# A change to a kernel

A Trainium2 kernel in raw Bass. Each change is traced through the code before it is run; then its result is given, and at the end why.

## The inputs

From the reference program:

~~~python
kernel_name = 'mk_lm_tower_d1_tok_ids512_r4_b9d835'
~~~

The reference program's inputs, by name, type and shape:

~~~text
x: int32 [16, 256]
L0_tok_emb_2: float32 [25000, 128]
L0_tok_emb_3: float32 [25000, 128]
L0_tok_emb_4: float32 [25000, 128]
L0_tok_proj_w: float32 [128, 384]
L0_tok_proj_b: float32 [128]
L0_attn_Wqkv: float32 [384, 128]
L0_attn_gamma: float32 [384]
L0_attn_beta: float32 [384]
L0_attn_Wproj: float32 [128, 128]
L0_attn_bproj: float32 [128]
L0_ffn_Wgate: float32 [128, 32]
L0_ffn_bgate: float32 [32]
L0_ffn_Wg: float32 [32, 128, 256]
L0_ffn_bg: float32 [32, 256]
L0_ffn_Wu: float32 [32, 128, 256]
L0_ffn_bu: float32 [32, 256]
L0_ffn_Wd: float32 [32, 256, 128]
L0_ffn_bd: float32 [32, 128]
~~~

## The kernel

This version passes the check below. Parts that the changes do not touch are left out, as marked.

~~~python
from contextlib import ExitStack
import concourse.bass as bass
from concourse import mybir
F32 = mybir.dt.float32
BF16 = mybir.dt.bfloat16
I16 = mybir.dt.int16
I32 = mybir.dt.int32
U32 = mybir.dt.uint32
ALU = mybir.AluOpType
ACT = mybir.ActivationFunctionType
AX = mybir.AxisListType.X
P = 128
B, S = 16, 256
NTOK = B * S
TPB = S // P
NT = NTOK // P
C = 128
NG = 3
VOCAB = 64
HASHED = 25000
HALO = 2
EPS = 1e-5
CAP = 4.0
HALF_UP = 2.0 ** -22
NE = 32
TOPK = 2
EPR = NE // B
FF = 256
FC = FF // P
REGION = NTOK + P
ROW = C + 4
NPAIR = TOPK * NTOK
NTILE = 96
NO_PAIR = 2.0 ** 30
ROUNDS = 4
RR = 4
BIG = 1.5 * 2.0 ** 23
FG = 4
NFG = NT // FG
FILL = (1, 2, 8, 10)
KEEP = (2, 1)
def live(b, n=B):
    return not isinstance(b, int) or 0 <= b < n
def last_gather(s):
    return isinstance(s, int) and s == B - 1
def upto(b, n=B):
    return min(b, n) if isinstance(b, int) else b
def after(eng, sem, count):
    if not isinstance(count, int) or count > 0:
        eng.wait_ge(sem, count)
def hold(eng, sem, count):
    if not isinstance(count, int) or count > 0:
        eng.wait_ge(sem, count)
        eng.nop(nofuse=True)
def steps(eng, first, steady, pairs, unroll, last, step):
    for b in range(first, steady):
        step(b, b % unroll)
    with eng.Fori(0, pairs) as i:
        for u in range(unroll):
            step(unroll * i + (steady + u), (steady + u) % unroll)
    for b in range(steady + pairs * unroll, last + 1):
        step(b, b % unroll)
def build(nc, x, emb, proj_w, proj_b, Wqkv, gamma, beta, Wproj, bproj, Wgate, bgate,
          Wg, bg, Wu, bu, Wd, bd, out):
    ctx = ExitStack()
    with ctx:
        def sb(name, shape, dt):
            return ctx.enter_context(nc.sbuf_tensor(name, shape, dt))
        sems = {}
        def sem(name):
            if name not in sems:
                sems[name] = ctx.enter_context(nc.semaphore(name))
            return sems[name]
        regions = nc.dram_tensor("regions", [NE * REGION, ROW], F32, kind="Internal").ap()
        results = nc.dram_tensor("results", [NPAIR, C], F32, kind="Internal").ap()
        ident = sb("ident", [P, P], F32)
        identb = sb("identb", [P, P], BF16)
        before = sb("before", [P, P], F32)
# ... lines 79 to 111 left out
        col3 = sb("col3", [P, 2, 3], BF16)
        rest_c = sb("rest_c", [P, 2, 2], F32)
        bp3 = sb("bp3", [3, C], BF16)
# ... lines 115 to 124 left out
        gramsT_mem = sb("gramsT_mem", [P, 2 * NG * S], F32)
# ... lines 126 to 153 left out
        att_mem = sb("att_mem", [P, 2 * ROUNDS * 4 * S], BF16)
        att = att_mem[:, :].rearrange("p (v r i a n) -> p v r i a n", v=2, r=ROUNDS, i=2, a=2)
        o_bias = sb("o_bias", [P, 2], F32)
        oi = sb("oi", [P, 2, S], I16)
# ... lines 158 to 161 left out
        lg = sb("lg", [P, TPB, NE + 8], F32)
        lg_all = sb("lg_all", [P, NT, NE + 8], F32)
        topi = sb("topi", [P, TPB, 8], U32)
        topf = sb("topf", [P, TPB, TOPK], F32)
        chosen = sb("chosen", [P, 2, TPB, TOPK, NE], F32)
        picks = sb("picks", [P, 2, TPB, NE], BF16)
        seen = sb("seen", [P, 2, TPB, NE], BF16)
        placed = sb("placed", [P, TPB, TOPK, NE], F32)
        slot = sb("slot", [P, RR, TPB * TOPK], U32)
        wgu = sb("wgu", [P, NE, 2 * FF], F32)
        wd = sb("wd", [P, NE, FC, C], F32)
        bias_f = sb("bias_f", [NE, 2 * FF + C], F32)
        bias3 = sb("bias3", [3 * NE, 2 * FF + C], BF16)
        sel3 = sb("sel3", [3 * NE, NE], BF16)
        total = sb("total", [P, NE], BF16)
        count = sb("count", [P, NE], F32)
        ntile_i = sb("ntile_i", [P, NE], I16)
        ntile = sb("ntile", [P, NE], F32)
        upto_t = sb("upto_t", [P, NE], F32)
        prev_t = sb("prev_t", [P, NE], F32)
        origin = sb("origin", [P, NE], F32)
        passed = sb("passed", [P, NE], F32)
        owner = sb("owner", [P, NE], F32)
        mapc = sb("mapc", [P, 2], F32)
        mapf = sb("mapf", [P, 2], F32)
        tmap = sb("tmap", [1, 2 * P], I32)
        den = sb("den", [P, NT], F32)
        e2 = sb("e2", [P, NT], F32)
        w12 = sb("w12", [P, TOPK, NT], F32)
        XR = 8
        YR = 4
        pair_i = sb("pair_i", [P, XR, 1], U32)
        xg = grams_mem[:, 0:XR * ROW].rearrange("p (r c) -> p r c", r=XR)
        tile_e = grams_mem[:, XR * ROW:XR * ROW + P]
        yy = row_mem[:, 0:YR * C].rearrange("p (r c) -> p r c", r=YR)
        xgT = row_mem[:, YR * C:YR * C + 2 * P].rearrange("p (r c) -> p r c", r=2)
        sg, hh, hhT = [gramsT_mem[:, i * 2 * FF:(i + 1) * 2 * FF] for i in range(3)]
        sg = sg.rearrange("p (r n) -> p r n", r=2)
        hh = hh.rearrange("p (r n) -> p r n", r=2)
        hhT = hhT.rearrange("p (r c n) -> p r c n", r=2, c=FC)
        y_fin = wgu[:, 0:NPAIR * C // P // (2 * FF), :].rearrange("p e n -> p (e n)")\
            .rearrange("p (g t k c) -> p g t k c", g=NFG, k=TOPK, t=FG)
        late = att_mem[:, :].bitcast(F32)
        e_all = late[:, 0:NT * NE].rearrange("p (t e) -> p t e", e=NE)
        spare = NT * NE
        bias_r = late[0:NE, spare:spare + 2 * FF + C]
        spare = 2 * (spare + 2 * FF + C)
        bias_m = att_mem[0:NE, spare:spare + 2 * FF + C]
        bank = [ctx.enter_context(nc.psum_tensor(f"bank{i}", [P, 512], F32)) for i in range(8)]
        def rows_sent(b, w):
            return 16 * TPB * TOPK * (b - w) // RR if isinstance(b, int) else 16 * TPB * TOPK // RR * (b - w)
        block = ctx.enter_context(nc.Block())
        @block.sync
        def _(sp):
            xr = x.rearrange("b (t p) -> (b t) p", p=P)
            sp.wait_ge(sem("tok_clear"), 1)
            sp.dma_start(tok_i[:, HALO:HALO + P], xr).then_inc(sem("tok_in"), 16)
            sp.dma_start(tok_i[1:NT, 0:HALO], xr[0:NT - 1, P - HALO:P]).then_inc(sem("tok_in"), 16)
            sp.dma_start(tok_i[0:NT - 1, HALO + P:], xr[1:NT, 0:2]).then_inc(sem("tok_in"), 16)
            sp.dma_start(wemb[:, :], proj_w).then_inc(sem("wemb_in"), 16)
            sp.dma_start(projb_bc[:, :], proj_b.rearrange("(a n) -> a n", a=1).to_broadcast([P, C]))\
                .then_inc(sem("projb_in"), 16)
            sp.dma_start(wqkv[:, :, :], Wqkv.rearrange("(g p) c -> p g c", p=P)).then_inc(sem("wattn_in"), 16)
            sp.dma_start(wproj[:, :], Wproj).then_inc(sem("wattn_in"), 16)
            sp.dma_start(rows7[0:3, :], gamma.rearrange("(g p) -> g p", p=P)).then_inc(sem("wattn_in"), 16)
            sp.dma_start(rows7[3:6, :], beta.rearrange("(g p) -> g p", p=P)).then_inc(sem("wattn_in"), 16)
            sp.dma_start(rows7[6:7, :], bproj.rearrange("(a p) -> a p", a=1)).then_inc(sem("wattn_in"), 16)
            sp.dma_start(wgate[:, :], Wgate).then_inc(sem("wgate_in"), 16)
            sp.dma_start(bgate_bc[:, :], bgate.rearrange("(a n) -> a n", a=1).to_broadcast([P, NE]))\
                .then_inc(sem("wgate_in"), 16)
            sp.dma_start(bias_f[:, 0:FF], bg).then_inc(sem("bias_in"), 16)
            sp.dma_start(bias_f[:, FF:2 * FF], bu).then_inc(sem("bias_in"), 16)
            sp.dma_start(bias_f[:, 2 * FF:], bd).then_inc(sem("bias_in"), 16)
            with sp.Fori(0, B) as b:
                sp.wait_ge(sem("grams_used"), b + 1)
                e = b * EPR
                sp.dma_start(wgu[:, bass.ds(e, EPR), 0:FF], Wg[bass.ds(e, EPR)].rearrange("e h i -> h e i"))\
                    .then_inc(sem("experts_in"), 16)
                sp.dma_start(wgu[:, bass.ds(e, EPR), FF:], Wu[bass.ds(e, EPR)].rearrange("e h i -> h e i"))\
                    .then_inc(sem("experts_in"), 16)
                sp.dma_start(wd[:, bass.ds(e, EPR)], Wd[bass.ds(e, EPR)].rearrange("e (c p) h -> p e c h", p=P))\
                    .then_inc(sem("experts_in"), 16)
            sp.wait_ge(sem("pad_made"), 1)
            sp.dma_start(regions.rearrange("(e r) c -> r e c", e=NE)[0:P],
                         pad_row[:, :].rearrange("p (a c) -> p a c", a=1).to_broadcast([P, NE, ROW]))\
                .then_inc(sem("pads_in"), 16)
            sp.wait_ge(sem("map_made"), 1)
            for w in range(RR):
                sp.wait_ge(sem(f"rows_sent{w}"), 16 * TPB * TOPK * B // RR)
            def load_tile(j, u):
                start = sp.value_load(tmap[0:1, bass.ds(P + j, 1)], min_val=0, max_val=NE * REGION - P)
                after(sp, sem("x_turned"), j - XR + 1)
                after(sp, sem("pair_kept"), j - XR + 1)
                sp.dma_start(xg[:, u, :], regions[bass.ds(start, P), :]).then_inc(sem(f"x_in{u}"), 16)
            steps(sp, 0, 8, 11, XR, NTILE - 1, load_tile)
            for u in range(XR):
                sp.wait_ge(sem(f"y_sent{u}"), 16 * NTILE // XR)
            res = results.rearrange("(t p k) c -> p t k c", k=TOPK, p=P)
            for g in range(NFG):
                sp.dma_start(y_fin[:, g], res[:, g * FG:(g + 1) * FG]).then_inc(sem(f"fin_in{g}"), 16)
        @block.gpsimd
        def _(pool):
            pool.memset(tok_i[:, :], 0).then_inc(sem("tok_clear"), 1)
            pool.memset(ident[:, :], 0.0).then_inc(sem("pool_c"), 1)
            pool.memset(before[:, :], 0.0).then_inc(sem("pool_c"), 1)
            pool.memset(pad_row[:, :], 0.0).then_inc(sem("pool_c"), 1)
# ... lines 268 to 274 left out
            pool.iota(number[:, :], pattern=[[TOPK * P, NT]], base=0, channel_multiplier=TOPK,
                      allow_small_or_imprecise_dtypes=True).then_inc(sem("iotas"), 1)
            pool.iota(iota_e[:, :], pattern=[[1, NE]], base=0, channel_multiplier=0,
                      allow_small_or_imprecise_dtypes=True).then_inc(sem("iotas"), 1)
            pool.iota(region0[:, :], pattern=[[REGION, NE]], base=P, channel_multiplier=0,
                      allow_small_or_imprecise_dtypes=True).then_inc(sem("iotas"), 1)
            pool.wait_ge(sem("ids_made"), 1)
            def gather(b, u):
                hold(pool, sem(f"grams_in{u}"), 16 * TPB * NG * ((b - u) // 2) if isinstance(b, int)
                      else 8 * TPB * NG * (b - u))
                pool.tensor_copy(id_ring[:, u, :].rearrange("p (t n) -> p t n", n=NG),
                                 ids[:, bass.ds(b * TPB, TPB), :]).then_inc(sem("ids_staged"), 1)
                hold(pool, sem("ids_staged"), b + 1)
                hold(pool, sem("grams_used"), b - 1)
# ... lines 289 to 296 left out
            def dispatch(s, u):
# ... lines 298 to 313 left out
                if live(b):
                    hold(pool, sem("top_made"), b + 1)
                    pool.tensor_copy(lg_all[:, bass.ds(b * TPB, TPB), :], lg[:, :, :]).then_inc(sem("lg_kept"), 1)
                b, w = s - 5, (u - 5) % RR
                if live(b):
# ... lines 319 to 325 left out
            def collect(j, u):
                hold(pool, sem("y_made"), j + 1)
                pool.indirect_dma_start(
                    results, bass.IndirectOffsetOnAxis(ap=pair_i[:, u, :], axis=0), yy[:, u % YR, :], None,
                    bounds_check=NPAIR - 1, oob_is_err=False).then_inc(sem(f"y_sent{u}"), 16)
            steps(pool, 0, 4, 11, XR, NTILE - 1, collect)
        @block.tensor
        def _(pe):
            pe.wait_ge(sem("ident_made"), 1)
            pe.wait_ge(sem("hashed"), 1)
            for n in range(NG):
                last = pe.transpose(bank[0][:, n * NT:(n + 1) * NT], hsh[:, n, 1:], ident[0:NT, 0:NT])
            last.then_inc(sem("ids_turned"), 1)
            pe.wait_ge(sem("wemb_in"), 16)
            for n in range(NG):
                last = pe.transpose(bank[1][:, n * C:(n + 1) * C], wemb[:, n * C:(n + 1) * C], ident[:, :])
            last.then_inc(sem("wemb_turned"), 1)
            pe.wait_ge(sem("wattn_in"), 80)
            for g in range(3):
                pe.transpose(bank[2][:, g * C:(g + 1) * C], wqkv[:, g, :], ident[:, :])
            pe.transpose(bank[3][:, 0:C], wproj[:, :], ident[:, :])
            pe.transpose(bank[3][:, C:C + 7], rows7[:, :], ident[0:7, 0:7]).then_inc(sem("wattn_turned"), 1)
            pe.wait_ge(sem("identb_made"), 1)
            pe.wait_ge(sem("bp_split"), 1)
            pe.transpose(bank[4][0:3, 0:C // 2].bitcast(BF16), col3[:, 0, :], identb[:, :]).then_inc(sem("bp_turned"), 1)
            pe.wait_ge(sem("setup_done"), 1)
            def turn(s, u):
                b, v = s, u
                if live(b):
                    pe.wait_ge(sem(f"grams_in{v}"), 8 * TPB * NG * (b - v) + 16 * TPB * NG)
                    after(pe, sem("gramsT_a"), b - 1)
                    after(pe, sem("gramsT_b"), b - 1)
                    for n in range(NG):
                        for t in range(TPB):
                            dst = bank[2 * v + n // 2][:, (n % 2) * S + t * P:(n % 2) * S + (t + 1) * P]
                            last = pe.transpose(dst, grams[:, v, t, n, :], ident[:, :])
                    last.then_inc(sem("grams_used"), 1)
            def embed(s, u):
                if not last_gather(s):
                    turn(s, u)
                b, v = s - 1, 1 - u
# ... lines 367 to 389 left out
            def keep_clock(n, to=5):
                for _ in range(n):
                    pe.matmul(bank[to][:, :], onesb[:, :], xsT[:, 0:512], start=True, stop=True)
            pe.wait_ge(sem("mean_made"), 1)
            pe.transpose(bank[0][0:1, 0:P], gn[:, C:C + 1], ident[:, :]).then_inc(sem("mean_turned"), 1)
            keep_clock(FILL[0])
            pe.wait_ge(sem("mrow_made"), 1)
            pe.matmul(bank[1][:, 0:C], mrow[:, :], mrow[:, :], start=True, stop=True).then_inc(sem("mm_made"), 1)
            for g in range(3):
                last = pe.matmul(bank[3][:, g:g + 1], wT[:, g * C:(g + 1) * C], gn[:, C:C + 1], start=True, stop=True)
            pe.wait_ge(sem("cov_made"), 1)
            pe.matmul(bank[2][:, 0:3 * C], cov[:, :], wT[:, :], start=True, stop=True).then_inc(sem("covw"), 1)
            keep_clock(FILL[1])
            pe.wait_ge(sem("wtc_made"), 1)
# ... lines 404 to 408 left out
            pe.transpose(bank[0][:, 0:C], wv[:, :], ident[:, :])
            pe.transpose(bank[1][0:3, 0:C // 2].bitcast(BF16), col3[:, 1, :], identb[:, :]).then_inc(sem("wv_turned"), 1)
            keep_clock(FILL[3])
            pe.wait_ge(sem("vT_made"), 1)
            def scores(b, v, q):
                c, i = q // 2, q % 2
                if q == 0:
                    pe.wait_ge(sem("qk_made"), b + 1)
                for half in range(2):
                    after(pe, sem(f"att_made{half}"), 4 * b + (q - 1))
                    g = half * (P // 2)
                    for par in range(2):
                        last = pe.matmul(bank[2 * half + i][:, par * S:(par + 1) * S],
                                         kT[g:g + P // 2, v, c * P:(c + 1) * P], qh[g:g + P // 2, v, 2 * i + par, :],
                                         start=True, stop=True)
                    last.then_inc(sem(f"scored{half}"), 1)
            def attend(s, u):
# ... lines 426 to 500 left out
                if live(b):
                    after(pe, sem("v_read"), b)
                    after(pe, sem("h2_made"), b - 2)
                    for t in range(TPB):
                        for part in range(3):
                            pe.matmul(bank[5][:, t * C:(t + 1) * C], xsT[:, bass.ds(b * S + t * P, P)],
                                      vT3[:, part, :], start=(part == 0), stop=False)
                        last = pe.matmul(bank[5][:, t * C:(t + 1) * C], onesb[0:3, :], bv3[:, :], start=False, stop=True)
                    last.then_inc(sem("v_out"), 1)
            steps(pe, -1, 5, 2, 4, B + 4, attend)
            pe.wait_ge(sem("total_made"), 1)
            pe.matmul(bank[0][:, 0:NE], onesb[:, :], total[:, :], start=True, stop=True).then_inc(sem("counted"), 1)
            pe.wait_ge(sem("map_cols"), 1)
            for i in range(2):
                pe.matmul(bank[1][0:1, i * P:(i + 1) * P], mapf[:, i:i + 1], ident[:, :], start=True, stop=True)
            pe.matmul(bank[1][:, 2 * P:3 * P], mapf[:, 0:1].to_broadcast([P, P]), ident[:, :], start=True, stop=True)\
                .then_inc(sem("map_turned"), 1)
            pe.wait_ge(sem("map_made"), 1)
            pe.wait_ge(sem("bias3_made"), 1)
            pe.wait_ge(sem("experts_in"), 16 * 3 * B)
            pe.wait_ge(sem("slot_read"), B)
            TURN0 = 3
            expert = {}
            earlier = [pe.alloc_register(f"earlier{k}") for k in range(2)]
            def expert_tile(j, u):
                if live(j, NTILE):
                    expert[u] = e = pe.value_load(tmap[0:1, bass.ds(j, 1)], min_val=0, max_val=NE - 1)
                    pe.wait_ge(sem("xgT_made"), j + 1)
                    after(pe, sem("hh_made"), j - 1)
                    gu = bank[u % 2]
                    pe.matmul(gu[:, 0:2 * FF], sel3[:, bass.ds(e, 1)].to_broadcast([3 * NE, P]),
                              bias3[:, 0:2 * FF], start=True, stop=False)
                    pe.matmul(gu[:, 0:2 * FF], xgT[:, u % 2, :],
                              wgu[:, bass.ds(e, 1), :].rearrange("p a n -> p (a n)"), start=False, stop=True)\
                        .then_inc(sem("gu_out"), 1)
                i = j - 2
                if live(i, NTILE):
                    w = u % 2
                    if isinstance(j, int):
                        e = pe.value_load(tmap[0:1, bass.ds(i, 1)], min_val=0, max_val=NE - 1)
                    else:
                        e = bass.RuntimeValue.of_register_unchecked(earlier[k], min_val=0, max_val=NE - 1) if (k := (u - TURN0) % XR) < 2 else expert[(u - 2) % XR]
                    pe.wait_ge(sem("hhT_made"), i + 1)
                    after(pe, sem("y_made"), i - 1)
                    yb = bank[6 + w]
                    pe.matmul(yb[:, 0:C], sel3[:, bass.ds(e, 1)].to_broadcast([3 * NE, P]),
                              bias3[:, 2 * FF:], start=True, stop=False)
                    for c in range(FC):
                        last = pe.matmul(yb[:, 0:C], hhT[:, w, c, :],
                                         wd[:, bass.ds(e, 1), c, :].rearrange("p a n -> p (a n)"),
                                         start=False, stop=(c == FC - 1))
                    last.then_inc(sem("y_out"), 1)
                i = j - 1
                if live(i, NTILE):
                    w = (u - 1) % 2
                    pe.wait_ge(sem("hh_made"), i + 1)
                    after(pe, sem("hhT_made"), i - 1)
                    for c in range(FC):
                        last = pe.transpose(bank[4 + w][:, c * P:(c + 1) * P], hh[:, w, c * P:(c + 1) * P], ident[:, :])
                    last.then_inc(sem("hh_turned"), 1)
                i = j + 2
                if live(i, NTILE):
                    w = (u + 2) % XR
                    pe.wait_ge(sem(f"x_in{w}"), 16 * (i // XR + 1) if isinstance(i, int) else 2 * (i - w) + 16)
                    after(pe, sem("xgT_made"), i - 1)
                    pe.transpose(bank[2 + w % 2][:, 0:P], xg[:, w, 0:C], ident[:, :]).then_inc(sem("x_turned"), 1)
                if not isinstance(j, int) and (u + 1 - TURN0) % XR == 0:
                    for k in range(2):
                        pe.reg_mov(earlier[k], expert[(u - 1 + k) % XR])
            for k in range(2):
                pe.reg_load(earlier[k], tmap[0:1, TURN0 - 2 + k:TURN0 - 1 + k])
            steps(pe, -2, TURN0, 11, XR, NTILE + 1, expert_tile)
        @block.scalar
        def _(act):
            act.wait_ge(sem("cols_made"), 1)
            def turn(s, u):
                b, v = s, u
                if live(b):
                    act.wait_ge(sem("grams_used"), b + 1)
                    after(act, sem("projected"), b - 1)
                    act.activation(gramsT[:, v, 2, 2:S - 1], bank[2 * v + 1][:, 2:S - 1], ACT.Copy)\
                        .then_inc(sem("gramsT_b"), 1)
            def embed(s, u):
                if not last_gather(s):
                    turn(s, u)
                b, v = s - 1, 1 - u
                if live(b):
                    act.wait_ge(sem("stats_made"), b + 1)
                    act.activation(sd[:, v, :], mv[:, v, :, 1], ACT.Sqrt, bias=eps[:, :]).then_inc(sem("sd_made"), 1)
                    act.wait_ge(sem("nmr_made"), b + 1)
                    after(act, sem("xs_made"), b - 1)
# ... lines 592 to 604 left out
            act.wait_ge(sem("bn_var"), 1)
            act.activation(bn_sd[:, :], muvar[:, 1, :], ACT.Sqrt, bias=eps[:, :]).then_inc(sem("bn_sd"), 1)
            act.wait_ge(sem("bn_made"), 1)
            def att_upper(b, v, q):
                act.wait_ge(sem("scored1"), 4 * b + (q + 1))
                if q == 0:
                    after(act, sem("attended"), b - 1)
                act.activation(att[:, v, 2 * (q // 2) + 1, q % 2].rearrange("p a n -> p (a n)"), bank[2 + q % 2][:, :],
                               ACT.Relu, scale=-1.0, bias=four[:, :]).then_inc(sem("att_made1"), 1)
            def attend(s, u):
                if live(s):
                    att_upper(s, u % 2, 0)
                b, v = s - 3, (u - 3) % 2
                if live(b):
                    act.wait_ge(sem("stats2_made"), b + 1)
                    act.activation(sd[:, v, :], mv[:, v, :, 1], ACT.Sqrt, bias=eps[:, :]).then_inc(sem("sd2_made"), 1)
                b, v = s, u % 2
                if live(b):
# ... lines 623 to 648 left out
                if live(b):
                    act.wait_ge(sem("x2_turned"), b + 1)
                    after(act, sem("routed"), b)
                    act.activation(x2T[:, :], bank[7][:, 0:S], ACT.Copy).then_inc(sem("x2T_made"), 1)
                b, v = s - 1, (u - 1) % 2
                if live(b):
                    act.wait_ge(sem("attended"), b + 1)
                    act.wait_ge(sem("o_bias_made"), b + 1)
                    after(act, sem("oT_made"), b - 1)
                    act.activation(oi[:, v, :], bank[6][:, 0:S], ACT.Identity, scale=o_scale[:, :], bias=o_bias[:, v:v + 1])\
                        .then_inc(sem("o_read"), 1)
            steps(act, -1, 5, 2, 4, B + 2, attend)
            act.wait_ge(sem("shifted"), 1)
            act.activation(e_all[:, :, :], e_all[:, :, :], ACT.Exp)
            act.activation(e2[:, :], e2[:, :], ACT.Exp).then_inc(sem("exps_made"), 1)
            def expert_tile(j, u):
                if live(j, NTILE):
                    act.wait_ge(sem("gu_out"), j + 1)
                    after(act, sem("hh_made"), j - 1)
                    act.activation(sg[:, u % 2, :], bank[u % 2][:, 0:FF], ACT.Silu).then_inc(sem("silu_made"), 1)
                i, w = j - 1, (u - 1) % 2
                if live(i, NTILE):
                    act.wait_ge(sem("hh_turned"), i + 1)
                    after(act, sem("y_out"), i - 1)
                    act.activation(hhT[:, w].rearrange("p c n -> p (c n)"), bank[4 + w][:, 0:FF], ACT.Copy)\
                        .then_inc(sem("hhT_made"), 1)
            steps(act, 0, 4, 11, XR, NTILE, expert_tile)
            o = out.rearrange("b (t p) c -> p (b t) c", p=P)
            for g in range(NFG):
                act.wait_ge(sem("fin_made"), g + 1)
                act.dma_start(o[:, g * FG:(g + 1) * FG, :], h_all[:, g * FG:(g + 1) * FG, :]).then_inc(sem("out_written"), 16)
            act.wait_ge(sem("out_written"), 16 * NFG)
        @block.vector
        def _(dve):
            chained = [0]
            def chain(ins):
                chained[0] += 1
                ins.then_inc(sem("dve_chain"), 1)
                dve.wait_ge(sem("dve_chain"), chained[0])
# ... lines 688 to 699 left out
            def push(dst, h, j):
                n = dst.shape[-1]
                t, q = h_t[:, 0:n], h_q[:, 0, 0:n]
                token = tok_f[:, HALO + P + j - n:HALO + P + j]
                chain(dve.scalar_tensor_tensor(out=t, in0=h, scalar=float(VOCAB), in1=token, op0=ALU.mult, op1=ALU.add))
                chain(dve.tensor_scalar(q, t, 1.0 / HASHED, BIG, ALU.mult, ALU.add))
                chain(dve.tensor_scalar(q, q, -BIG, -float(HASHED), ALU.add, ALU.mult))
                chain(dve.tensor_tensor(dst, t, q, ALU.add))
# ... lines 708 to 716 left out
            dve.wait_ge(sem("ident_made"), 1)
            dve.tensor_copy(identb[:, :], ident[:, :]).then_inc(sem("identb_made"), 1)
            dve.wait_ge(sem("before_made"), 1)
            dve.tensor_copy(beforeb[:, :], before[:, :])
# ... lines 721 to 727 left out
            chain(dve.tensor_scalar(upper[:, :], part_f[:, :], float(P // 2), None, ALU.is_ge))
            chain(dve.tensor_scalar(o_scale[:, :], upper[:, :], -0.5, 0.25, ALU.mult, ALU.add))
            def split(part0, part1, part2, w, r1, r2):
                chain(dve.tensor_copy(part0, w))
                chain(dve.tensor_tensor(r1, w, part0, ALU.subtract))
                chain(dve.tensor_copy(part1, r1))
                chain(dve.tensor_tensor(r2, r1, part1, ALU.subtract))
                chain(dve.tensor_copy(part2, r2))
            dve.wait_ge(sem("wemb_turned"), 1)
            dve.tensor_copy(wembT[:, :, :].rearrange("p n c -> p (n c)"), bank[1][:, 0:NG * C])
            dve.wait_ge(sem("wattn_turned"), 1)
            dve.tensor_copy(wT[:, :], bank[2][:, 0:3 * C])
            dve.tensor_copy(wprojT[:, :], bank[3][:, 0:C])
            chain(dve.tensor_copy(cols7[:, :], bank[3][:, C:C + 7]))
            split(qkT3[:, 0, :], qkT3[:, 1, :], qkT3[:, 2, :], wT[:, 0:2 * C], rest[:, :], rest2[:, :])
            split(prT3[:, 0, :], prT3[:, 1, :], prT3[:, 2, :], wprojT[:, :], rest[:, 0:C], rest2[:, 0:C])
            split(col3[:, 0, 0:1], col3[:, 0, 1:2], col3[:, 0, 2:3], cols7[:, 6:7], rest_c[:, 0, 0:1], rest_c[:, 0, 1:2])
            dve.sem_inc(sem("bp_split"), 1)
            dve.wait_ge(sem("bp_turned"), 1)
            chain(dve.tensor_copy(bp3[:, :], bank[4][0:3, 0:C // 2].bitcast(BF16)))
            dve.sem_inc(sem("setup_done"), 1)
            dve.sem_inc(sem("cols_made"), 1)
            dve.wait_ge(sem("bias_in"), 48)
            chain(dve.tensor_copy(bias3[0:NE, :], bias_f[:, :]))
            chain(dve.tensor_tensor(bias_r[:, :], bias_f[:, :], bias3[0:NE, :], ALU.subtract))
            chain(dve.tensor_copy(bias_m[:, :], bias_r[:, :]))
            chain(dve.tensor_copy(bias3[NE:2 * NE, :], bias_m[:, :]))
            chain(dve.tensor_tensor(bias_r[:, :], bias_r[:, :], bias_m[:, :], ALU.subtract))
            chain(dve.tensor_copy(bias3[2 * NE:3 * NE, :], bias_r[:, :]))
            for i in range(3):
                chain(dve.tensor_copy(sel3[i * NE:(i + 1) * NE, :], identb[0:NE, 0:NE]))
            dve.sem_inc(sem("bias3_made"), 1)
            dve.wait_ge(sem("projb_in"), 16)
            def turn(s, u):
                b, v = s, u
                if live(b):
                    dve.wait_ge(sem("grams_used"), b + 1)
                    after(dve, sem("projected"), b - 1)
                    dve.tensor_copy(gramsT[:, v, 0, 1:S], bank[2 * v][:, 1:S])
                    dve.tensor_copy(gramsT[:, v, 1, 1:S - 1], bank[2 * v][:, S + 1:2 * S - 1]).then_inc(sem("gramsT_a"), 1)
            def embed(s, u):
# ... lines 769 to 776 left out
                if live(b):
                    dve.wait_ge(sem("projected"), b + 1)
                    hb = h_all[:, bass.ds(b * TPB, TPB), :]
                    dve.tensor_tensor(hb, bank[4 + v][:, 0:S].rearrange("p (t c) -> p t c", c=C),
                                      projb_bc[:, :].rearrange("p (a c) -> p a c", a=1).to_broadcast([P, TPB, C]),
                                      ALU.add).then_inc(sem("h_made"), 1)
                    hold(dve, sem("h_made"), b + 1)
                    for t in range(TPB):
# ... lines 785 to 793 left out
                    dve.scalar_tensor_tensor(out=nmr[:, v, :], in0=mv[:, v, :, 0], scalar=-1.0, in1=rstd[:, v, :],
                                             op0=ALU.mult, op1=ALU.mult).then_inc(sem("nmr_made"), 1)
                if last_gather(s):
                    turn(s, u)
            steps(dve, 0, 4, 5, 2, B + 1, embed)
            dve.wait_ge(sem("xs_turned"), B)
            dve.tensor_scalar(gn[:, :], bank[7][:, 0:C + 1], 1.0 / NTOK, None, ALU.mult).then_inc(sem("mean_made"), 1)
            dve.wait_ge(sem("mean_turned"), 1)
            dve.tensor_copy(mrow[:, :], bank[0][0:1, 0:P]).then_inc(sem("mrow_made"), 1)
            dve.wait_ge(sem("mm_made"), 1)
            dve.tensor_tensor(cov[:, :], gn[:, 0:C], bank[1][:, 0:C], ALU.subtract).then_inc(sem("cov_made"), 1)
            dve.wait_ge(sem("covw"), 1)
            dve.tensor_tensor(wtc[:, :], wT[:, :], bank[2][:, 0:3 * C], ALU.mult).then_inc(sem("wtc_made"), 1)
            dve.wait_ge(sem("muvar_made"), 1)
            dve.tensor_copy(muvar[:, :, :].rearrange("p a g -> p (a g)"), bank[3][:, 0:6]).then_inc(sem("bn_var"), 1)
# ... lines 809 to 823 left out
            def att_lower(b, v, q):
                dve.wait_ge(sem("scored0"), 4 * b + (q + 1))
                if q == 0:
                    after(dve, sem("attended"), b - 1)
                dve.tensor_scalar(att[:, v, 2 * (q // 2), q % 2].rearrange("p a n -> p (a n)"), bank[q % 2][:, :],
                                  CAP, None, ALU.min).then_inc(sem("att_made0"), 1)
            def attend(s, u):
# ... lines 831 to 838 left out
                if live(b):
# ... lines 840 to 842 left out
                    dve.scalar_tensor_tensor(out=nmr[:, v, :], in0=mv[:, v, :, 0], scalar=-1.0, in1=rstd[:, v, :],
                                             op0=ALU.mult, op1=ALU.mult).then_inc(sem("nmr2_made"), 1)
                if live(s):
                    att_lower(s, u % 2, 1)
                b, v = s - 5, (u - 5) % 2
                if live(b):
                    dve.wait_ge(sem("ranked"), b + 1)
                    after(dve, sem("slot_made"), b)
                    dve.tensor_tensor(placed[:, :, :, :], chosen[:, v],
                                      bank[7][:, TPB * NE:2 * TPB * NE].rearrange("p (t a e) -> p t a e", a=1, e=NE)
                                      .to_broadcast([P, TPB, TOPK, NE]), ALU.mult).then_inc(sem("slot_read"), 1)
                b = s - 4
                if live(b):
                    dve.wait_ge(sem("routed"), b + 1)
                    after(dve, sem("lg_kept"), b)
                    dve.tensor_tensor(lg[:, :, 0:NE],
                                      bank[7][:, 0:TPB * NE].rearrange("p (t e) -> p t e", e=NE),
                                      bgate_bc[:, :].rearrange("p (a e) -> p a e", a=1).to_broadcast([P, TPB, NE]),
                                      ALU.add).then_inc(sem("logits_made"), 1)
                b, v = s - 1, (u - 1) % 2
                if live(b):
# ... lines 864 to 963 left out
            chain(dve.scalar_tensor_tensor(out=mapf[:, 1:2], in0=part_f[:, :], scalar=-float(P), in1=mapc[:, 1:2],
                                           op0=ALU.mult, op1=ALU.add))
            chain(dve.tensor_scalar(mapf[:, 1:2], mapf[:, 1:2], 0.0, None, ALU.max))
            chain(dve.tensor_scalar(mapf[:, 0:1], mapc[:, 0:1], float(NE - 1), None, ALU.min))
            dve.sem_inc(sem("map_cols"), 1)
            dve.wait_ge(sem("map_turned"), 1)
            dve.tensor_copy(tmap[:, :], bank[1][0:1, 0:2 * P]).then_inc(sem("map_made"), 1)
            chain(dve.tensor_copy(tile_e, bank[1][:, 2 * P:3 * P]))
            def sent(i, u):
                return 16 * (i // XR + 1) if isinstance(i, int) else 2 * (i - u) + 16
            def expert_tile(j, u):
                if isinstance(j, int) and j == 1:
                    dve.wait_ge(sem("exps_made"), 1)
                    chain(dve.tensor_reduce(den[:, :], e_all[:, :, :], AX, ALU.add))
                    chain(dve.reciprocal(w12[:, 0, :], den[:, :]))
                    chain(dve.tensor_tensor(w12[:, 1, :], w12[:, 0, :], e2[:, :], ALU.mult))
                i = j - 1
                if live(i, NTILE):
                    w = (u - 1) % 2
                    dve.wait_ge(sem("silu_made"), i + 1)
                    after(dve, sem("hh_turned"), i - 1)
                    dve.tensor_tensor(hh[:, w, :], sg[:, w, :], bank[w][:, FF:2 * FF], ALU.mult).then_inc(sem("hh_made"), 1)
                i = j - 3
                if live(i, NTILE):
                    w = (u - 3) % YR
                    dve.wait_ge(sem("y_out"), i + 1)
                    q = (u - 3 - YR) % XR
                    after(dve, sem(f"y_sent{q}"), sent(i - YR, q))
                    dve.tensor_copy(yy[:, w, :], bank[6 + w % 2][:, 0:C]).then_inc(sem("y_made"), 1)
                i = j + 1
                if live(i, NTILE):
                    w = (u + 1) % XR
                    dve.wait_ge(sem("x_turned"), i + 1)
                    after(dve, sem("gu_out"), i - 1)
                    dve.tensor_copy(xgT[:, w % 2, :], bank[2 + w % 2][:, 0:P]).then_inc(sem("xgT_made"), 1)
                    after(dve, sem(f"y_sent{w}"), sent(i - XR, w))
                    dve.scalar_tensor_tensor(out=pair_i[:, w, :], in0=xg[:, w, C + 1:C + 2], scalar=tile_e[:, bass.ds(i, 1)],
                                             in1=xg[:, w, C:C + 1], op0=ALU.not_equal, op1=ALU.add)\
                        .then_inc(sem("pair_kept"), 1)
            steps(dve, -1, 7, 11, XR, NTILE + 2, expert_tile)
            for g in range(NFG):
                dve.wait_ge(sem(f"fin_in{g}"), 16)
                for k in range(TOPK):
                    for t in range(FG):
                        tt = g * FG + t
                        last = dve.scalar_tensor_tensor(out=h_all[:, tt, :], in0=y_fin[:, g, t, k, :],
                                                        scalar=w12[:, k, tt:tt + 1], in1=h_all[:, tt, :],
                                                        op0=ALU.mult, op1=ALU.add)
                    last.then_inc(sem("fin_part"), 1)
                    dve.wait_ge(sem("fin_part"), TOPK * g + k + 1)
                dve.sem_inc(sem("fin_made"), 1)
_INS = ['x', 'L0_tok_emb_2', 'L0_tok_emb_3', 'L0_tok_emb_4', 'L0_tok_proj_w', 'L0_tok_proj_b', 'L0_attn_Wqkv',
        'L0_attn_gamma', 'L0_attn_beta', 'L0_attn_Wproj', 'L0_attn_bproj', 'L0_ffn_Wgate', 'L0_ffn_bgate',
        'L0_ffn_Wg', 'L0_ffn_bg', 'L0_ffn_Wu', 'L0_ffn_bu', 'L0_ffn_Wd', 'L0_ffn_bd']
def kernel(**inputs):
# ... lines 1019 to 1024 left out
    for name in _INS:
        a = _np.ascontiguousarray(inputs[name])
        arrays[f"in_{name}"] = a
        aps[name] = nc.dram_tensor(f"in_{name}", a.shape, _mybir.dt.from_np(a.dtype), kind="ExternalInput").ap()
    out = nc.dram_tensor("out_h", (B, S, C), F32, kind="ExternalOutput").ap()
# ... lines 1030 to 1034 left out
~~~

## The check

Each version is built for the chip and then run in the instruction-level simulator with its race detector on. The run must end, and the outputs must be finite and agree with the reference within bounds. A version can fail by a data race, a semaphore race, a deadlock, NaN or inf, wrong values, a read of memory that it has not written, or a refusal by the build. The simulator fills memory that was never written with NaN and refuses most reads of bytes that still belong to an earlier tile. The race detector takes semaphore waits and drains, with what follows from them, as order. Queue order serves between TensorE's matmuls and transposes, except in the row-tile case below; on another engine it does not order a compute instruction's write after an earlier compute instruction's read, whatever the distance. It also counts as data races, when nothing orders them, two engines on one PSUM bank and 32-partition quadrant, reads included; two matmuls from different row tiles of one tiling mode into one bank and quadrant; and two Pool instructions in which different Q7 cores both read or both write the same 16 partitions, the cores being counted from each operand's start partition. A wait on an engine's compute instruction covers its earlier compute instructions. Most reads of SBUF or PSUM bytes last written under another tensor's name are refused, padding included.

## Change 1, to the kernel above

~~~diff
--- before.py
+++ after.py
@@ -171,7 +171,8 @@
         wgu = sb("wgu", [P, NE, 2 * FF], F32)
         wd = sb("wd", [P, NE, FC, C], F32)
         bias_f = sb("bias_f", [NE, 2 * FF + C], F32)
-        bias3 = sb("bias3", [3 * NE, 2 * FF + C], BF16)
+        biasT = sb("biasT", [P, 2 * FC, NE], F32)
+        bias3 = sb("bias3", [3 * NE, C], BF16)
         sel3 = sb("sel3", [3 * NE, NE], BF16)
         total = sb("total", [P, NE], BF16)
         count = sb("count", [P, NE], F32)
@@ -190,23 +191,24 @@
         w12 = sb("w12", [P, TOPK, NT], F32)
         XR = 8
         YR = 4
+        WR = 4
+        bias_r4 = sb("bias_r4", [P, WR, 2 * FC], F32)
         pair_i = sb("pair_i", [P, XR, 1], U32)
         xg = grams_mem[:, 0:XR * ROW].rearrange("p (r c) -> p r c", r=XR)
         tile_e = grams_mem[:, XR * ROW:XR * ROW + P]
         yy = row_mem[:, 0:YR * C].rearrange("p (r c) -> p r c", r=YR)
         xgT = row_mem[:, YR * C:YR * C + 2 * P].rearrange("p (r c) -> p r c", r=2)
-        sg, hh, hhT = [gramsT_mem[:, i * 2 * FF:(i + 1) * 2 * FF] for i in range(3)]
+        sg, hhT = [gramsT_mem[:, i * 2 * FF:(i + 1) * 2 * FF] for i in range(2)]
         sg = sg.rearrange("p (r n) -> p r n", r=2)
-        hh = hh.rearrange("p (r n) -> p r n", r=2)
-        hhT = hhT.rearrange("p (r c n) -> p r c n", r=2, c=FC)
+        hhT = hhT.rearrange("p (r n) -> p r n", r=2)
         y_fin = wgu[:, 0:NPAIR * C // P // (2 * FF), :].rearrange("p e n -> p (e n)")\
             .rearrange("p (g t k c) -> p g t k c", g=NFG, k=TOPK, t=FG)
         late = att_mem[:, :].bitcast(F32)
         e_all = late[:, 0:NT * NE].rearrange("p (t e) -> p t e", e=NE)
         spare = NT * NE
-        bias_r = late[0:NE, spare:spare + 2 * FF + C]
-        spare = 2 * (spare + 2 * FF + C)
-        bias_m = att_mem[0:NE, spare:spare + 2 * FF + C]
+        wr = late[:, spare:spare + WR * 2 * FF].rearrange("p (r n) -> p r n", r=WR)
+        bias_r = late[0:NE, spare:spare + C]
+        bias_m = att_mem[0:NE, 2 * (spare + C):2 * (spare + C) + C]
         bank = [ctx.enter_context(nc.psum_tensor(f"bank{i}", [P, 512], F32)) for i in range(8)]
         def rows_sent(b, w):
             return 16 * TPB * TOPK * (b - w) // RR if isinstance(b, int) else 16 * TPB * TOPK // RR * (b - w)
@@ -347,7 +349,11 @@
             pe.transpose(bank[3][:, C:C + 7], rows7[:, :], ident[0:7, 0:7]).then_inc(sem("wattn_turned"), 1)
             pe.wait_ge(sem("identb_made"), 1)
             pe.wait_ge(sem("bp_split"), 1)
-            pe.transpose(bank[4][0:3, 0:C // 2].bitcast(BF16), col3[:, 0, :], identb[:, :]).then_inc(sem("bp_turned"), 1)
+            pe.transpose(bank[5][0:3, 0:C // 2].bitcast(BF16), col3[:, 0, :], identb[:, :]).then_inc(sem("bp_turned"), 1)
+            pe.wait_ge(sem("bias_in"), 48)
+            for c in range(2 * FC):
+                last = pe.transpose(bank[4][:, P + c * NE:P + (c + 1) * NE], bias_f[:, c * P:(c + 1) * P], ident[0:NE, 0:NE])
+            last.then_inc(sem("bias_turned"), 1)
             pe.wait_ge(sem("setup_done"), 1)
             def turn(s, u):
                 b, v = s, u
@@ -519,57 +525,37 @@
             pe.wait_ge(sem("bias3_made"), 1)
             pe.wait_ge(sem("experts_in"), 16 * 3 * B)
             pe.wait_ge(sem("slot_read"), B)
-            TURN0 = 3
-            expert = {}
-            earlier = [pe.alloc_register(f"earlier{k}") for k in range(2)]
             def expert_tile(j, u):
                 if live(j, NTILE):
-                    expert[u] = e = pe.value_load(tmap[0:1, bass.ds(j, 1)], min_val=0, max_val=NE - 1)
                     pe.wait_ge(sem("xgT_made"), j + 1)
+                    pe.wait_ge(sem("gate_staged"), j + 1)
+                    pe.wait_ge(sem("up_staged"), j + 1)
                     after(pe, sem("hh_made"), j - 1)
-                    gu = bank[u % 2]
-                    pe.matmul(gu[:, 0:2 * FF], sel3[:, bass.ds(e, 1)].to_broadcast([3 * NE, P]),
-                              bias3[:, 0:2 * FF], start=True, stop=False)
-                    pe.matmul(gu[:, 0:2 * FF], xgT[:, u % 2, :],
-                              wgu[:, bass.ds(e, 1), :].rearrange("p a n -> p (a n)"), start=False, stop=True)\
-                        .then_inc(sem("gu_out"), 1)
+                    for c in range(2 * FC):
+                        last = pe.matmul(bank[u % 2][:, c * P:(c + 1) * P], wr[:, u % WR, c * P:(c + 1) * P],
+                                         xgT[:, u % 2, :], start=True, stop=True)
+                    last.then_inc(sem("gu_out"), 1)
                 i = j - 2
                 if live(i, NTILE):
                     w = u % 2
-                    if isinstance(j, int):
-                        e = pe.value_load(tmap[0:1, bass.ds(i, 1)], min_val=0, max_val=NE - 1)
-                    else:
-                        e = bass.RuntimeValue.of_register_unchecked(earlier[k], min_val=0, max_val=NE - 1) if (k := (u - TURN0) % XR) < 2 else expert[(u - 2) % XR]
-                    pe.wait_ge(sem("hhT_made"), i + 1)
+                    e = pe.value_load(tmap[0:1, bass.ds(i, 1)], min_val=0, max_val=NE - 1)
+                    pe.wait_ge(sem("hh_made"), i + 1)
                     after(pe, sem("y_made"), i - 1)
                     yb = bank[6 + w]
                     pe.matmul(yb[:, 0:C], sel3[:, bass.ds(e, 1)].to_broadcast([3 * NE, P]),
-                              bias3[:, 2 * FF:], start=True, stop=False)
+                              bias3[:, :], start=True, stop=False)
                     for c in range(FC):
-                        last = pe.matmul(yb[:, 0:C], hhT[:, w, c, :],
+                        last = pe.matmul(yb[:, 0:C], hhT[:, w, c * P:(c + 1) * P],
                                          wd[:, bass.ds(e, 1), c, :].rearrange("p a n -> p (a n)"),
                                          start=False, stop=(c == FC - 1))
                     last.then_inc(sem("y_out"), 1)
-                i = j - 1
-                if live(i, NTILE):
-                    w = (u - 1) % 2
-                    pe.wait_ge(sem("hh_made"), i + 1)
-                    after(pe, sem("hhT_made"), i - 1)
-                    for c in range(FC):
-                        last = pe.transpose(bank[4 + w][:, c * P:(c + 1) * P], hh[:, w, c * P:(c + 1) * P], ident[:, :])
-                    last.then_inc(sem("hh_turned"), 1)
                 i = j + 2
                 if live(i, NTILE):
                     w = (u + 2) % XR
                     pe.wait_ge(sem(f"x_in{w}"), 16 * (i // XR + 1) if isinstance(i, int) else 2 * (i - w) + 16)
                     after(pe, sem("xgT_made"), i - 1)
                     pe.transpose(bank[2 + w % 2][:, 0:P], xg[:, w, 0:C], ident[:, :]).then_inc(sem("x_turned"), 1)
-                if not isinstance(j, int) and (u + 1 - TURN0) % XR == 0:
-                    for k in range(2):
-                        pe.reg_mov(earlier[k], expert[(u - 1 + k) % XR])
-            for k in range(2):
-                pe.reg_load(earlier[k], tmap[0:1, TURN0 - 2 + k:TURN0 - 1 + k])
-            steps(pe, -2, TURN0, 11, XR, NTILE + 1, expert_tile)
+            steps(pe, -2, 3, 11, XR, NTILE + 1, expert_tile)
         @block.scalar
         def _(act):
             act.wait_ge(sem("cols_made"), 1)
@@ -661,18 +647,23 @@
             act.wait_ge(sem("shifted"), 1)
             act.activation(e_all[:, :, :], e_all[:, :, :], ACT.Exp)
             act.activation(e2[:, :], e2[:, :], ACT.Exp).then_inc(sem("exps_made"), 1)
+            act.wait_ge(sem("map_made"), 1)
+            act.wait_ge(sem("experts_in"), 16 * 3 * B)
             def expert_tile(j, u):
                 if live(j, NTILE):
                     act.wait_ge(sem("gu_out"), j + 1)
                     after(act, sem("hh_made"), j - 1)
-                    act.activation(sg[:, u % 2, :], bank[u % 2][:, 0:FF], ACT.Silu).then_inc(sem("silu_made"), 1)
-                i, w = j - 1, (u - 1) % 2
+                    for c in range(FC):
+                        last = act.activation(sg[:, u % 2, c * P:(c + 1) * P], bank[u % 2][:, c * P:(c + 1) * P],
+                                              ACT.Silu, bias=bias_r4[:, u % WR, c:c + 1])
+                    last.then_inc(sem("silu_made"), 1)
+                i = j + 2
                 if live(i, NTILE):
-                    act.wait_ge(sem("hh_turned"), i + 1)
-                    after(act, sem("y_out"), i - 1)
-                    act.activation(hhT[:, w].rearrange("p c n -> p (c n)"), bank[4 + w][:, 0:FF], ACT.Copy)\
-                        .then_inc(sem("hhT_made"), 1)
-            steps(act, 0, 4, 11, XR, NTILE, expert_tile)
+                    e = act.value_load(tmap[0:1, bass.ds(i, 1)], min_val=0, max_val=NE - 1)
+                    after(act, sem("gu_out"), i - WR + 1)
+                    act.activation(wr[:, (u + 2) % WR, 0:FF], wgu[:, bass.ds(e, 1), 0:FF].rearrange("p a n -> p (a n)"),
+                                   ACT.Copy).then_inc(sem("gate_staged"), 1)
+            steps(act, -2, 4, 11, XR, NTILE - 1, expert_tile)
             o = out.rearrange("b (t p) c -> p (b t) c", p=P)
             for g in range(NFG):
                 act.wait_ge(sem("fin_made"), g + 1)
@@ -744,12 +735,14 @@
             split(col3[:, 0, 0:1], col3[:, 0, 1:2], col3[:, 0, 2:3], cols7[:, 6:7], rest_c[:, 0, 0:1], rest_c[:, 0, 1:2])
             dve.sem_inc(sem("bp_split"), 1)
             dve.wait_ge(sem("bp_turned"), 1)
-            chain(dve.tensor_copy(bp3[:, :], bank[4][0:3, 0:C // 2].bitcast(BF16)))
+            chain(dve.tensor_copy(bp3[:, :], bank[5][0:3, 0:C // 2].bitcast(BF16)))
+            dve.wait_ge(sem("bias_turned"), 1)
+            chain(dve.tensor_copy(biasT[:, :, :].rearrange("p c e -> p (c e)"), bank[4][:, P:P + 2 * FC * NE]))
             dve.sem_inc(sem("setup_done"), 1)
             dve.sem_inc(sem("cols_made"), 1)
             dve.wait_ge(sem("bias_in"), 48)
-            chain(dve.tensor_copy(bias3[0:NE, :], bias_f[:, :]))
-            chain(dve.tensor_tensor(bias_r[:, :], bias_f[:, :], bias3[0:NE, :], ALU.subtract))
+            chain(dve.tensor_copy(bias3[0:NE, :], bias_f[:, 2 * FF:]))
+            chain(dve.tensor_tensor(bias_r[:, :], bias_f[:, 2 * FF:], bias3[0:NE, :], ALU.subtract))
             chain(dve.tensor_copy(bias_m[:, :], bias_r[:, :]))
             chain(dve.tensor_copy(bias3[NE:2 * NE, :], bias_m[:, :]))
             chain(dve.tensor_tensor(bias_r[:, :], bias_r[:, :], bias_m[:, :], ALU.subtract))
@@ -981,8 +974,13 @@
                 if live(i, NTILE):
                     w = (u - 1) % 2
                     dve.wait_ge(sem("silu_made"), i + 1)
-                    after(dve, sem("hh_turned"), i - 1)
-                    dve.tensor_tensor(hh[:, w, :], sg[:, w, :], bank[w][:, FF:2 * FF], ALU.mult).then_inc(sem("hh_made"), 1)
+                    after(dve, sem("y_out"), i - 1)
+                    for c in range(FC):
+                        last = dve.scalar_tensor_tensor(out=hhT[:, w, c * P:(c + 1) * P],
+                                                        in0=bank[w][:, FF + c * P:FF + (c + 1) * P],
+                                                        scalar=bias_r4[:, (u - 1) % WR, FC + c:FC + c + 1],
+                                                        in1=sg[:, w, c * P:(c + 1) * P], op0=ALU.add, op1=ALU.mult)
+                    last.then_inc(sem("hh_made"), 1)
                 i = j - 3
                 if live(i, NTILE):
                     w = (u - 3) % YR
@@ -1000,7 +998,16 @@
                     dve.scalar_tensor_tensor(out=pair_i[:, w, :], in0=xg[:, w, C + 1:C + 2], scalar=tile_e[:, bass.ds(i, 1)],
                                              in1=xg[:, w, C:C + 1], op0=ALU.not_equal, op1=ALU.add)\
                         .then_inc(sem("pair_kept"), 1)
-            steps(dve, -1, 7, 11, XR, NTILE + 2, expert_tile)
+                i = j + 2
+                if live(i, NTILE):
+                    e = dve.value_load(tmap[0:1, bass.ds(i, 1)], min_val=0, max_val=NE - 1)
+                    w = (u + 2) % WR
+                    after(dve, sem("hh_made"), i - WR + 1)
+                    dve.tensor_copy(bias_r4[:, w, :].rearrange("p (c a) -> p c a", a=1), biasT[:, :, bass.ds(e, 1)])
+                    dve.tensor_copy(wr[:, w, FF:2 * FF], wgu[:, bass.ds(e, 1), FF:2 * FF].rearrange("p a n -> p (a n)"))\
+                        .then_inc(sem("up_staged"), 1)
+            dve.wait_ge(sem("experts_in"), 16 * 3 * B)
+            steps(dve, -2, 5, 11, XR, NTILE + 2, expert_tile)
             for g in range(NFG):
                 dve.wait_ge(sem(f"fin_in{g}"), 16)
                 for k in range(TOPK):
~~~

### Trace

1. Hunks in order.
- SBUF: `biasT` [128,4,32] F32 is new, `bias3` shrinks to [96,128] BF16, and `bias_r4` [128,4,4] F32 is new.
- Views: `hh` goes and `hhT` moves to gramsT_mem 512:1024. `wr` takes att_mem from float 1024, and `bias_r`/`bias_m` shrink.
- PE setup: the bp transpose moves to bank 5, and four bias transposes go to bank 4 cols 128:256, with `bias_turned`.
- PE tile loop: four matmuls per tile use `wr` as stationary. The hh transposes and carried registers go, and y waits `hh_made`.
- ACT: biased Silu per chunk, staging of the gate weights with `gate_staged`, and steps from -2 to 95.
- DVE setup: bp3 reads bank 5, `biasT` is copied, and the bias split covers only the down part.
- DVE loop: fused add and multiply into `hhT`, staging of bias and up weights with `up_staged`, and steps(-2, 5, ..., 98).

2. Space and extents. Per partition, `biasT` adds 512 B, `bias_r4` adds 64 B and `bias3` falls from 1280 B to 256 B, so the total shrinks. att_mem holds 2*4*4*256 = 8192 bf16, or 4096 floats. `e_all` takes 0:1024 and `wr` takes 1024:3072, which fits and does not overlap. `bias_r` is floats 1024:1152 and `bias_m` is bf16 2304:2432, or floats 1152:1216, so these two are disjoint. They share bytes with `wr` and with att, but are finished in a chained DVE setup sequence before `bias3_made`. gramsT_mem holds 1536 floats, and sg 0:512 with hhT 512:1024 fits.

3. Setup transposes. `bias_f` [32,640] arrives in three DMAs on `bias_in`, and PE waits the full 48. Chunks 0,1 are gate and 2,3 are up. Each [32,128] chunk becomes [128,32] at bank 4 columns 128+32c, ending at 256. All four use rows 0:32 and the same row tile. Can PE write bank 4 while DVE reads the bp result? DVE now reads `bank[5][0:3, ...]`, a different bank. DVE then waits `bias_turned` and reads bank 4. `chain` completes before `setup_done`, which gates PE's later use of banks 4 and 5. The waits form no cycle: SP's bias DMAs need only `tok_clear`.

4. Orientation. With `wr` [h, i-chunk] stationary and `xgT` [h, token] moving, the result is [i, token], which occupies 4*128 = 512 fp32 columns, one full bank. Each chunk is its own start/stop group, so the bit clearing by later starts harms nothing: no chunk accumulates. Chunks 0,1 are gate and 2,3 (from FF) are up. `bias_r4[:, slot, c]` holds `biasT[:, c, e]`, a per-partition bias on i, which is the right axis. ACT gives silu(gate+bg), and DVE gives (up+bu)*sg. `hhT[:, w, c*P:...]` is [i, token], the stationary operand for `wd[:, e, c, :]`, giving [token, C]. The down bias stays `sel3` against all of `bias3`, now exactly that part.

5. Operand legality. The DVE op has one PSUM tensor (`bank[w]`), one SBUF tensor (`sg`) and a [128,1] SBUF scalar, all from partition 0. The skill page on PSUM forbids two PSUM tensor inputs, and only one is used here. The ACT bias is [128,1]. Staged copies are [128,256] to [128,256] and [128,4,1] to [128,4,1]. The operands of the `wr` and `wd` matmuls are fp32 on both sides.

6. First trips. PE at j=-2 turns tile 0, and at j=-1 tile 1. ACT stages gate tiles 0 and 1 at j=-2,-1, then waits gu_out 1. DVE stages up 0 at j=-2. At j=-1 it makes xgT 0 and stages up 1. PE j=0 needs xgT_made 1, gate_staged 1 and up_staged 1, all available. ACT j=0 then does Silu and stages tile 2, and DVE j=0 makes xgT 1 and stages tile 2. DVE j=1 waits silu_made 1 for hh 0, and also `exps_made`, which ACT issues before its loop.

7. Middle trip j=20. PE needs gate_staged 21 (ACT step 18), up_staged 21 (DVE step 18), xgT_made 21 (DVE step 19) and hh_made 19 (DVE step 19). Its y for tile 18 needs hh_made 19. DVE step 20 writes hh 19 after silu_made 20, then y_out 18 (tile 17, PE step 19). Its y copy needs y_out 18, and its xgT 21 needs x_turned 22, from PE step 19. Does PE step 19 need DVE step 20? It asks xgT_made 20 and up_staged 20, from steps 18 and 17. No cycle.

8. Reuse of `wr` and `bias_r4`. ACT writes slot i%4 after gu_out i-3, so tile i-4 has been multiplied. DVE waits hh_made i-3, which means its own scalar read of tile i-4 is done and, through silu_made and gu_out, ACT's bias read and PE's weight read too. Is the bias copy, which has no increment, visible to ACT? `up_staged` sits on the later DVE copy, whose wait covers it, PE waits it, and ACT follows through gu_out. DVE's scalar read follows silu_made by the same path.

9. Reuse of the rest. hhT tile i waits y_out i-1, which covers tile i-2. sg tile j waits hh_made j-1. Bank j%2 also waits hh_made j-1, covering DVE's read of the up half and, through silu_made, ACT's read. ACT and DVE do not read one bank together, since DVE waits silu_made. Bank 1's earlier `tile_e` read is chained before DVE's first staging, so PE's tile 1 follows it.

10. Loop seams. PE runs -2..2, then 3..90, then 91..97. ACT runs 4..91 in the loop and ends at 95; its largest looped i is 93. DVE runs 5..92 in the loop, so i=j+2 is at most 94. Starting at 5 rather than 7 makes the `sent` waits run earlier. At j=5, w=6 and i=6 give 2*(6-8-6)+16 = 0, and q=6 gives 2*(-2-6)+16 = 0. At j=6 both give 0 again. The next trip, j=13, gives 16. j=7 gives 16 for q=0, as the static form would. A wait for at least 0 passes and no slot was in use; only an unseen builder limit on a zero count could object.

11. Index loads. ACT waits `map_made` before its loads of `tmap`. DVE's own tmap copy precedes the chained `tile_e`, whose wait covers it. Both wait experts_in 768 before reading `wgu`. The final DMA into `y_fin`, in wgu's bytes, waits all y_sent, which follow every gu_out and thus every staging read.

12. att_mem takeover. ACT's `o_read` waits attended through 16 before any gate write. DVE's first staging follows `map_turned`, which PE issues after its attention steps, so PE's att reads are complete. Attend is partly left out, but these printed waits suffice. The removed PE registers had no other reader, since y now loads `e` each step.

13. Weighing. The riskiest new access is the four-slot `wr` and `bias_r4` ring written by two engines. It is closed by `after(dve, sem("hh_made"), i - WR + 1)` and `after(act, sem("gu_out"), i - WR + 1)`. The remaining doubt is the zero-valued register waits and register count. The forecast is a pass.

Verdict before the run: it passes the check (chance of passing: 84 in 100).

### Result

The version passed the check.

## Why change 1 passed

A near version failed with a data race:

~~~text
RaceCondition: Single-core race (core 0)
WRITE(bias_r4) without proper synchronization with prior op READ(bias_r4) which is DVE instruction #780, but this WRITE is only synchronized with DVE instructions through #779.
Prior Instruction I-5826 : DVE TensorScalarPtr wait:S[silu_made]>=1 out=[dt.float32@gramsT_mem_set+512:[[1536, 128], [1, 128]]] in=[dt.float32@bank0_set+256:[[512, 128], [1, 128]], dt.float32@bias_r4_set+2:[[16, 128], [1, 1]], dt.float32@gramsT_mem_set:[[1536, 128], [1, 128]]] op0=AluOpType.add reverse0=False op1=AluOpType.mult reverse1=False apply_transpose=False is_tensor_scalar_addr=False is_scalar_tensor_tensor=True is_tensor_tensor_scan=False negate_second_output=False 
[cut]
~~~

From that version to this one:

~~~diff
--- before.py
+++ after.py
@@ -1003,5 +1003,5 @@
                     e = dve.value_load(tmap[0:1, bass.ds(i, 1)], min_val=0, max_val=NE - 1)
                     w = (u + 2) % WR
-                    after(dve, sem("gu_out"), i - WR + 1)
+                    after(dve, sem("hh_made"), i - WR + 1)
                     dve.tensor_copy(bias_r4[:, w, :].rearrange("p (c a) -> p c a", a=1), biasT[:, :, bass.ds(e, 1)])
                     dve.tensor_copy(wr[:, w, FF:2 * FF], wgu[:, bass.ds(e, 1), FF:2 * FF].rearrange("p a n -> p (a n)"))\
~~~

The easiest place to break was the reuse of a `bias_r4` slot. DVE reads tile i's up bias there as the `scalar` of its `hhT` op, and four tiles later DVE overwrites it. Only `after(dve, sem("hh_made"), i - WR + 1)` closes this. `hh_made` rises on the last `scalar_tensor_tensor` of a tile, so the value i-3 shows that tile i-4's scalar reads are done.

The near version waited `gu_out` instead. That shows PE's matmuls have read the slot's weights and says nothing about a later DVE read. The message names the read of `bias_r4_set+2` after `silu_made>=1`: slot 0, column FC, tile 0, instruction #780. The overwriting instruction is not named. It is likely the bias copy for tile 4 at j=2, where the newest DVE completion known falls one short, at #779. At j=2 the new line waits `hh_made` 1, on tile 0's second chunk, which covers #780.

The deciding rule is the check's: queue order on DVE does not order a write after an earlier read. The message applies it. ACT's bias read is covered too, since tile 0's `hh_made` follows `silu_made` 1. Whether the near version would misbehave on a chip was not run.

The trace in hindsight. The forecast was right. Step 8 decided it: it paired the scalar read of tile i-4 with `hh_made` i-3, the exact ordering whose absence the near version's message reports, and step 13 named that ring as the riskiest access. Recounted: the slot distance of 4, the `wr` extent 1024:3072, DVE's loop range 5..92, and `sent` equal to 0 at j=5 and j=6. The result settles both doubts of step 13: zero-valued register waits and the register count are accepted by the build and the simulator. Step 12 rests partly on left-out attend lines, because the increments of `attended` are not printed.

To carry over. When a ring slot is read by PE as weights and by DVE itself as a scalar, check that the refill waits on the semaphore of the last reader, the same engine's own read included, because an earlier consumer's semaphore does not cover it.
